# A change to a kernel

A Trainium2 kernel in raw Bass. Each change is traced through the code before it is run; then its result is given, and at the end why.

## The inputs

The reference program's inputs, by name, type and shape:

~~~text
x: float32 [6250, 128]
src: int32 [100000]
dst: int32 [100000]
edge_attr_128: float32 [100000, 128]
edge_type_8: int32 [100000]
L0_gnn_W: float32 [128, 128]
L0_gnn_b: float32 [128]
L0_gnn_We: float32 [128, 128]
L0_gnn_be: float32 [128]
L1_gnn_q_w: float32 [128, 128]
L1_gnn_q_b: float32 [128]
L1_gnn_k_w: float32 [128, 128]
L1_gnn_v_w: float32 [128, 128]
L1_gnn_out_w: float32 [128, 128]
L1_gnn_out_b: float32 [128]
L1_gnn_g1: float32 [128]
L1_gnn_b1: float32 [128]
L1_gnn_lin1_w: float32 [512, 128]
L1_gnn_lin1_b: float32 [512]
L1_gnn_lin2_w: float32 [128, 512]
L1_gnn_lin2_b: float32 [128]
L1_gnn_g2: float32 [128]
L1_gnn_b2: float32 [128]
L2_gnn_W1: float32 [8, 128, 256]
L2_gnn_root1: float32 [128, 256]
L2_gnn_b1: float32 [256]
L2_gnn_W2: float32 [8, 256, 128]
L2_gnn_root2: float32 [256, 128]
L2_gnn_b2: float32 [128]
L3_gnn_Wq: float32 [128, 128]
L3_gnn_bq: float32 [128]
L3_gnn_Wk: float32 [128, 128]
L3_gnn_bk: float32 [128]
L3_gnn_Wv: float32 [128, 128]
L3_gnn_bv: float32 [128]
L3_gnn_Wskip: float32 [128, 128]
L3_gnn_bskip: float32 [128]
L3_gnn_Wgate: float32 [256, 128]
L3_gnn_Wfuse: float32 [128, 128]
~~~

## The kernel

This version passes the check below. Parts that the changes do not touch are left out, as marked.

~~~python
from contextlib import ExitStack
import concourse.bass as bass
from concourse import mybir
P = 128
D = 128
N = 6250
E = 100000
NW = 50
NP = NW * P
REST = N - (N // P) * P
LASTW = N // P
T = 832
TB = 7
TA = TB * P
EP, EC = 125, E // 125
RELS = 8
HS = 8
S = 16
NS = T // S
# ... lines 20 to 30 left out
class Chain:
    def __init__(self, eng, sem):
        self.eng, self.sem, self.n = eng, sem, 0
    def step(self, ins):
        ins.then_inc(self.sem, 1)
# ... lines 36 to 50 left out
def windows_of(nc, g, engine, first, count=4, at=TA, top=NW - 1):
    _, values = nc.values_load_multi_w_load_instructions(
        g.rows[0:1, bass.ds(first + at, count)], engines=(engine,), min_val=0, max_val=top,
        skip_runtime_bounds_check_because="tile_tables clamps every entry to this range")
    return values
# ... lines 56 to 64 left out
class Stage:
# ... lines 66 to 71 left out
    def sb(self, name, shape, dt=F32):
        return self.ctx.enter_context(self.nc.sbuf_tensor(f"{self.name}_{name}", shape, dt))
    def ps(self, name, shape=(P, 512), dt=F32):
        return self.ctx.enter_context(self.nc.psum_tensor(f"{self.name}_{name}", list(shape), dt))
def survey(nc, g, sem, a):
# ... lines 77 to 79 left out
    with Stage(nc, "sv") as st:
# ... lines 81 to 83 left out
        dsti, part = st.sb("dsti", [EP, EC], I32), st.sb("part", [EP, EC], I32)
# ... lines 85 to 100 left out
        pf, ps = st.ps("pf"), st.ps("ps")
# ... lines 102 to 107 left out
        with nc.Block() as block:
# ... lines 109 to 127 left out
            def _(pool):
                nc.gpsimd.iota(g.iota_i[:, :], [[1, P]], base=0, channel_multiplier=0).then_inc(made, 1)
                nc.gpsimd.iota(g.tile_i[:, :], [[P, TB]], base=0, channel_multiplier=1).then_inc(made, 1)
# ... lines 131 to 159 left out
            def _(dve):
# ... lines 161 to 185 left out
                nc.vector.tensor_copy(digit[:, :], part[:, :]).then_inc(digits, 1)
# ... lines 187 to 252 left out
def tables(nc, g, sem, a, early, scratch):
# ... lines 254 to 258 left out
    with Stage(nc, "od") as od:
        si, part = g.sources, od.sb("part", [EP, EC], I32)
# ... lines 261 to 264 left out
    with Stage(nc, "tb") as st:
# ... lines 266 to 275 left out
        ps = st.ps("ps")
# ... lines 277 to 285 left out
        slot, turn_of = {}, {}
# ... lines 287 to 289 left out
        with nc.Block() as block:
            @block.sync
            def _(sp):
# ... lines 293 to 299 left out
                sp.dma_start(g.rows[:, :], g.rows_d).then_inc(out, 16)
# ... lines 301 to 307 left out
                sp.dma_start(view(g.keys_d.tensor, P + T * P, [[P, 1], [1, P]]), pads[:, :]).then_inc(kept, 16)
# ... lines 309 to 313 left out
                for k in range(K):
# ... lines 315 to 318 left out
                    sp.dma_start(g.node_d[k * 5 * P:(k + 1) * 5 * P, :].rearrange("(w p) f -> p w f", p=P),
                                 hn[:, slot[k], :, :]).then_inc(hn_out[slot[k]], 16)
                for b in range(4):
                    sp.wait_ge(hn_out[b], 16 * len([k for k in range(K) if slot[k] == b]))
# ... lines 323 to 332 left out
            def _(act):
# ... lines 334 to 359 left out
                for k in BY_ACT:
                    if turn_of[k]:
                        act.wait_ge(hn_out[slot[k]], 16 * turn_of[k])
# ... lines 363 to 383 left out
            def _(dve):
# ... lines 385 to 393 left out
                for i in range(GR):
# ... lines 395 to 397 left out
                    nc.vector.tensor_tensor(low[:, i % 2, :, :], lo[:, cols].unsqueeze(1).broadcast_to([EP, P, W]),
                                            lows[:, :, :], ALU.is_equal).then_inc(built, 1)
                    nc.vector.tensor_tensor(high[:, i % 2, :, :], hi[:, cols].unsqueeze(1).broadcast_to([EP, NW, W]),
                                            highs[:, :, :], ALU.is_equal).then_inc(built, 1)
# ... lines 402 to 428 left out
                nc.vector.tensor_scalar(nsrc[:, :], ps[:, 0:NW], 1.0, None, ALU.max).then_inc(asked, 1)
# ... lines 430 to 435 left out
                for k in range(K):
                    if k not in BY_ACT:
                        if turn_of[k]:
                            dve.wait_ge(hn_out[slot[k]], 16 * turn_of[k])
# ... lines 440 to 471 left out
def sort_edges(nc, g, sem, src, dst, etype, attr):
    LO, HI = P, NW
    S = 4
    with Stage(nc, "so") as st:
        pay = st.sb("pay", [EP, EC, 4], I32)
        flat = st.sb("flat", [EP, 3, EC], I32)
        part = st.sb("part", [EP, EC], I32)
        digit, mask, run, pos, ones = (st.sb(k, [EP, EC]) for k in ("digit", "mask", "run", "pos", "ones"))
        posi = st.sb("posi", [EP, EC], I32)
        count, total, base = (st.sb(k, [EP, P]) for k in ("count", "total", "base"))
        before = st.sb("before", [EP, EP])
        pay_s, idx_s = st.sb("pay_s", [EP, S, 4], I32), st.sb("idx_s", [EP, S], I32)
        frow = st.sb("frow", [EP, S, D])
        ps, pb = st.ps("ps"), st.ps("pb")
# ... lines 486 to 490 left out
        with nc.Block() as block:
# ... lines 492 to 569 left out
            def _(pool):
                with pool.If(pool.value_load(g.unsorted[0:1, 0:1], min_val=0, max_val=E) > 0):
                    nc.gpsimd.iota(pay[:, :, 3:4], [[1, EC], [0, 1]], base=0, channel_multiplier=EC).then_inc(staged, 1)
# ... lines 573 to 713 left out
def gather_nodes(nc, g, sem, name, table, index, coef, weights, biases, scale, queries):
    R = 32
    G = 4
    B = 6
    V = 4
    with Stage(nc, name) as st:
        rows = st.sb("rows", [P, R, D])
        sel = st.sb("sel", [P, V, G, P])
        ps = [st.ps(f"ps{b}") for b in range(B)]
        nodes = Nodes(nc, g, sem, st, name, weights, biases, False, scale, queries)
        gathered = [sem(f"{name}_g{r}") for r in range(R // G)]
        sel_made, summed, added = sem(name + "_sel"), sem(name + "_summed"), sem(name + "_added")
        with nc.Block() as block:
            @block.gpsimd
            def _(pool):
                for t in range(MOST):
                    n = t // G
                    if t >= R and t % G == 0:
                        pool.wait_ge(summed, t - R + G)
                    pool.indirect_dma_start(rows[:, t % R, :], None, table, bass.IndirectOffsetOnAxis(index[:, t:t + 1], 0)) \
                        .then_inc(gathered[n % (R // G)], 16)
# ... lines 735 to 745 left out
            def _(act):
                act.wait_ge(nodes.ready, 1)
                for k in range(NW):
                    act.wait_ge(added, min(S * (k + 3) + 12, T))
# ... lines 750 to 753 left out
            def _(pe):
                pe.wait_ge(nodes.ready, 1)
                for t in range(T):
                    n, i, r = t // G, t // S, t % S
                    if t % G == 0:
                        pe.wait_ge(sel_made, n + 1)
                        if t < MOST:
                            pe.wait_ge(gathered[n % (R // G)], 16 * (G * (n // (R // G)) + min(G, MOST - t)))
                    if t % 2 == 0 and t >= B:
                        pe.wait_ge(added, t - B + 2)
                    nc.tensor.matmul(ps[t % B][:, 0:D], sel[:, n % V, t % G, :], rows[:, t % R, :],
                                     start=True, stop=True).then_inc(summed, 1)
# ... lines 766 to 773 left out
            def _(dve):
                windows = []
                def make_sel(n):
                    if n >= V:
                        dve.wait_ge(summed, G * (n - V + 1))
                    for s in range(G):
                        t = n * G + s
                        ins = nc.vector.tensor_scalar(sel[:, n % V, s, :], g.iota[:, :], g.dloc[:, t:t + 1],
                                                      coef[:, t:t + 1], ALU.is_equal, ALU.mult)
                    ins.then_inc(sel_made, 1)
                def add(t):
                    if t % S == 0:
                        windows[:] = windows_of(nc, g, mybir.EngineType.DVE, t, S)
                    x = nodes.x_of(windows[t % S])
                    if t % 2 == 0:
                        dve.wait_ge(summed, t + 2)
                    if t >= 1:
                        dve.wait_ge(added, t)
                    nc.vector.tensor_tensor(x, x, ps[t % B][:, 0:D], ALU.add).then_inc(added, 1)
# ... lines 793 to 811 left out
def gather_first(nc, g, sem, a, queries, own):
    R = 16
    G = 4
    B = 4
    H = 8
# ... lines 817 to 820 left out
    DVE_, ACT_, SP_ = mybir.EngineType.DVE, mybir.EngineType.Activation, mybir.EngineType.SP
    with Stage(nc, "l0e") as st:
        rows = st.sb("rows", [P, R, 2 * D])
        sel = st.sb("sel", [P, 2, G, P])
# ... lines 825 to 829 left out
        deg, both, part, more, has = (st.sb("deg", [P, 1]), st.sb("both", [P, 2]), st.sb("part", [P, 2]), st.sb("more", [P, 1]),
# ... lines 831 to 838 left out
        ps = [st.ps(f"ps{b}") for b in range(B)]
        pzt, pz, ph, pv = st.ps("pzt"), st.ps("pz"), st.ps("ph"), st.ps("pv")
        gathered = [sem(f"l0e_g{r}") for r in range(R)]
        loaded = [sem(f"l0e_a{r}") for r in range(R)]
# ... lines 843 to 856 left out
        with nc.Block() as block:
            @block.gpsimd
            def _(pool):
                for t in range(T):
                    if t >= R and t % G == 0:
                        pool.wait_ge(summed, t - R + G)
                    pool.indirect_dma_start(rows[:, t % R, 0:D], None, table,
                                            bass.IndirectOffsetOnAxis(g.src_i[:, t:t + 1], 0)).then_inc(gathered[t % R], 16)
            @block.sync
            def _(sp):
# ... lines 867 to 881 left out
                def steps(features):
                    def rows_of(i):
                        first = windows_of(nc, g, SP_, R * i, R, 0, E - P)
                        for r in range(R):
                            e0 = first[r]
                            reach(sp, summed, R * (i - 1) + r + 1)
                            sp.dma_start(rows[:, r, D:2 * D], features[bass.ds(e0, P), :]).then_inc(loaded[r], 16)
# ... lines 889 to 915 left out
            def _(act):
                def widen(n, b):
                    act.wait_ge(chosen, n + 1)
                    reach(act, summed, G * (n - 1))
                    nc.scalar.copy(sel[:, b, :, :], narrow[:, b, :, :].rearrange("p n t -> p t n")).then_inc(widened, 1)
                def scale_sums(k):
# ... lines 922 to 926 left out
                    nc.scalar.activation(ndst[:, :], part[:, 0:1], ACT.Sqrt).then_inc(rooted0, 1)
                    nc.scalar.activation(z[:, 1, :], acc[:, bass.ds(v * W0 + D, D)], ACT.Copy,
                                         scale=part[:, 0:1]).then_inc(scaled0, 1)
# ... lines 930 to 995 left out
            def _(pe):
                def tile(i, r):
# ... lines 998 to 1003 left out
                    nc.tensor.matmul(ps[r % B][:, 2 * D:W0], sel[:, r // G % 2, r % G, :], of_rel[:, r // G % 2, r % G, :],
                                     start=True, stop=True).then_inc(summed, 1)
# ... lines 1006 to 1053 left out
            def _(dve):
                c = Chain(dve, dv)
                def add(t, s, w):
                    dve.wait_ge(summed, t + 1)
                    reach(dve, added, t)
                    one = acc[:, bass.ds(w * W0, W0)]
                    nc.vector.tensor_tensor(one, one, ps[s][:, 0:W0], ALU.add).then_inc(added, 1)
                def choose(n, b):
# ... lines 1062 to 1066 left out
                    nc.vector.tensor_tensor(
                        of_rel[:, b, :, :], g.rel[:, bass.ds(G * n, G)].unsqueeze(2).broadcast_to([P, G, RELS]),
                        g.iota[:, 0:RELS].unsqueeze(1).broadcast_to([P, G, RELS]), ALU.is_equal).then_inc(chosen, 1)
                def group(t0, ws=None):
                    if ws is None:
                        ws = windows_of(nc, g, DVE_, t0)
                    for s in range(G):
                        add(t0 + s, s, ws[s])
                def count(k, v):
                    reach(dve, scaled0, 2 * k)
                    reach(dve, rooted0, k)
                    base = 5 * k
                    nc.vector.tensor_reduce(deg[:, :], acc[:, bass.ds(v * W0 + 2 * D, RELS)], X, ALU.add).then_inc(degreed_step, 1)
                    dve.wait_ge(degreed_step, base + 1)
                    nc.vector.tensor_scalar(both[:, 0:1], deg[:, :], 1.0, None, ALU.max).then_inc(degreed_step, 1)
                    nc.vector.tensor_scalar(both[:, 1:2], deg[:, :], 1.0, None, ALU.add).then_inc(degreed_step, 1)
                    nc.vector.tensor_scalar(has[:, :], deg[:, :], 0.0, None, ALU.is_gt).then_inc(degreed_step, 1)
                    dve.wait_ge(degreed_step, base + 4)
                    nc.vector.reciprocal(part[:, :], both[:, :]).then_inc(degreed_step, 1)
                    dve.wait_ge(degreed_step, base + 5)
                    nc.vector.tensor_scalar(more[:, :], part[:, 1:2], 1.0, None, ALU.add).then_inc(degreed, 1)
# ... lines 1088 to 1122 left out
                def steps(i, tiles=True, more=True):
                    v5, v4, v3 = ranked(i)
                    if tiles:
                        ws = windows_of(nc, g, DVE_, R * i - G, R)
# ... lines 1127 to 1166 left out
def after_first(nc, g, sem):
    W0 = 2 * D + RELS
    acc3 = g.acc0[:, :].rearrange("p (w f) -> p w f", f=W0)
    with Stage(nc, "l0b") as st:
        pc = st.ps("pc")
        dv, restored, lined = (sem("l0b_" + k) for k in ("dv", "restored", "lined"))
        with nc.Block() as block:
            @block.tensor
            def _(pe):
                pe.wait_ge(restored, 1)
                nc.tensor.matmul(pc[:, 0:NS], g.ones[0:1, :], g.dloc[0:1, 0:T:S], start=True, stop=True).then_inc(lined, 1)
            @block.vector
            def _(dve):
                c = Chain(dve, dv)
                late = slice((TB - 1) * P, TB * P)
                nc.vector.tensor_copy(g.dloc[:, late], g.late[:, 0, :]).then_inc(restored, 1)
# ... lines 1183 to 1190 left out
class Outputs:
    H = 2
# ... lines 1193 to 1225 left out
    def store(self, sp, k):
# ... lines 1227 to 1236 left out
        rows = min(P, N - v * P)
        sp.wait_ge(self.done, k + 1)
        sp.dma_start(self.out[v * P:v * P + rows, :], self.res[0:rows, k % 2, :]).then_inc(self.sent, 16)
    def land(self, sp):
        sp.wait_ge(self.sent, 16 * self.EACH)
    def share(self, act, k):
# ... lines 1243 to 1247 left out
        for h in range(self.H):
            at = h * (D // self.H)
            act.nop(nofuse=True)
            ins = nc.scalar.activation(self.z[:, at:at + D // self.H], self.acc[:, self.part(v, at, D // self.H)],
                                       ACT.Copy, scale=self.den[:, h:h + 1])
        ins.then_inc(self.evened, 1)
    def part(self, v, at, n):
# ... lines 1255 to 1305 left out
    def weigh(self, dve, k):
        dve.wait_ge(self.apart, k + 1)
        if k >= 1:
            dve.wait_ge(self.done, k)
        self.nc.vector.scalar_tensor_tensor(self.diff[:, 1, :], self.gates[:, 0, :], 1.0, self.diff[:, 0, :],
                                            ALU.add, ALU.mult).then_inc(self.weighed, 1)
# ... lines 1312 to 1318 left out
def attention_edges(nc, g, sem, name, heads, queries, first, acc, aw, outputs=None):
    HD = D // heads
    G = 4
    GS = S // G
    R = 48
    RG = R // G
    V = 4
    own = 2 * heads if first else heads
    late = outputs is not None
    LAG = 7
    TB3 = 512 // aw
    NB = 2 if late else 3
    with Stage(nc, name) as st:
        o = outputs(st) if late else None
        rows = g.xh[:, 0:R * 2 * D].rearrange("p (r f) -> p r f", f=2 * D)
# ... lines 1334 to 1336 left out
        sel = st.sb("sel", [P, V, G, P])
# ... lines 1338 to 1360 left out
        ps = [st.ps(f"ps{b}") for b in range(NB)]
# ... lines 1362 to 1373 left out
        def slot(t):
            return ps[t // TB3 % NB][:, t % TB3 * aw:(t % TB3 + 1) * aw]
        with nc.Block() as block:
            @block.gpsimd
            def _(pool):
                for t in range(MOST):
                    n = t // G
                    if t >= R and t % G == 0:
                        pool.wait_ge(weighted, n - RG + 1)
                    pool.indirect_dma_start(rows[:, t % R, :], None, g.pair_d,
                                            bass.IndirectOffsetOnAxis(g.src_i[:, t:t + 1], 0)).then_inc(gathered[n % RG], 16)
            @block.sync
            def _(sp):
# ... lines 1387 to 1390 left out
                for s in range(NS):
# ... lines 1392 to 1404 left out
                    if late and s >= LAG + 2:
                        o.store(sp, s - LAG - 2)
                        o.fetch(sp, s - LAG)
                if late:
                    for k in range(NS - LAG - 2, o.EACH):
# ... lines 1410 to 1414 left out
            def _(pe):
                held = {}
                def look_up(n):
                    if n % GS == 0:
                        held["ws"] = windows_of(nc, g, mybir.EngineType.PE, n * G, S)
                    ws = held["ws"][n % GS * G:n % GS * G + G]
                    pe.wait_ge(widened, n // GS + 1)
                    if n >= 2:
                        pe.wait_ge(used, n - 1)
                    for i in range(G):
                        mm = nc.tensor.matmul(pq[n % 2][:, i * D:(i + 1) * D], wide[:, n // GS % 2, n % GS * G + i, :],
                                              queries[:, bass.ds(ws[i] * D, D)], start=True, stop=True)
                    mm.then_inc(looked, 1)
                def turn_scores(b):
                    pe.wait_ge(reduced, GS * (b + 1))
# ... lines 1430 to 1445 left out
                def turn_weights(b):
                    pe.wait_ge(expd, b + 1)
                    if b >= 2:
                        pe.wait_ge(weighted, GS * (b - 1))
# ... lines 1450 to 1454 left out
                def spread_alpha(b):
                    pe.wait_ge(diagd, b + 1)
                    if b >= 2:
                        pe.wait_ge(factored, b - 1)
                        pe.wait_ge(taken, b - 1)
                        pe.wait_ge(weighted, GS * (b - 1))
                    nc.tensor.matmul(pw[b % 2][:, 2 * P:2 * P + 2 * HS], g.ones[0:HS, :], diag[:, :],
                                     start=True, stop=True).then_inc(alpha_spread, 1)
                def sum_up(t):
                    n = t // G
                    if t % G == 0:
                        pe.wait_ge(weighted, n + 1)
                        pe.wait_ge(beside, n + 1)
                        pe.wait_ge(sel_made, n + 1)
                    if t >= TB3 * NB and t % TB3 == 0:
                        pe.wait_ge(added, t - TB3 * (NB - 1))
                    nc.tensor.matmul(slot(t), sel[:, n % V, t % G, :], ve[:, n % V, t % G, :],
                                     start=True, stop=True).then_inc(summed, 1)
# ... lines 1473 to 1477 left out
                for s in range(NS + 3):
                    b, z, y, k = s - 1, s - 2, s - 3, s - LAG
                    has_a, has_b, has_z, has_y, has_k = s < NS, 0 <= b < NS, 0 <= z < NS, y >= 0, late and k >= 0
                    if has_b:
                        turn_scores(b)
                    if has_a:
                        look_up(GS * s + 2)
# ... lines 1485 to 1489 left out
                    if has_a:
                        look_up(GS * s + 3)
# ... lines 1492 to 1498 left out
                    if s < NS - 1:
                        look_up(GS * s + 4)
# ... lines 1501 to 1505 left out
                    if s < NS - 1:
                        look_up(GS * s + 5)
# ... lines 1508 to 1518 left out
                if late:
                    for k in range(NS + 3 - LAG, o.EACH):
# ... lines 1521 to 1524 left out
            def _(act):
                def widen(s):
                    act.wait_ge(selt_made, s + 1)
                    if s >= 2:
                        act.wait_ge(looked, GS * (s - 1))
# ... lines 1530 to 1543 left out
                def take_weights(b):
                    act.wait_ge(ex_turned, b + 1)
                    act.wait_ge(alpha_spread, b + 1)
                    if b >= 2:
                        act.wait_ge(beside, GS * (b - 1))
                    kinds = 2 if first else 1
                    nc.scalar.copy(weights[:, b % 2, 0:kinds, :, :], px[b % 2][:, 0:kinds, :, :]).then_inc(taken, 1)
                def put_beside(n):
                    b = n // GS
                    act.wait_ge(taken, b + 1)
                    if n >= V:
                        act.wait_ge(summed, G * (n - V + 1))
                    k = n % GS * G
                    if first:
                        ins = nc.scalar.copy(ve[:, n % V, :, D:].rearrange("p i (k h) -> p i k h", k=2),
                                             weights[:, b % 2, :, k:k + G, :].rearrange("p k i h -> p i k h"))
                    else:
                        ins = nc.scalar.copy(ve[:, n % V, :, D:], weights[:, b % 2, 0, k:k + G, 0:heads])
                    ins.then_inc(beside, 1)
                act.wait_ge(set_up, 1)
                widen(0)
                for s in range(NS + 3):
                    b, z, y, k = s - 1, s - 2, s - 3, s - LAG
                    if late and k >= 1:
                        o.squash(act, k - 1)
                    if y >= 0:
                        put_beside(GS * y + 3)
                    if 0 <= z < NS:
                        for j in range(3):
                            put_beside(GS * z + j)
                    if s + 1 < NS:
# ... lines 1575 to 1579 left out
                    if 0 <= b < NS:
                        exps(b)
                        take_weights(b)
                if late:
                    o.squash(act, NS + 2 - LAG)
                    for k in range(NS + 3 - LAG, o.EACH):
# ... lines 1586 to 1590 left out
            def _(dve):
                windows = {}
                def make_selt(s):
                    dve.wait_ge(local_in[s % 2], 16 * (s // 2 + 1))
                    if s >= 2:
                        dve.wait_ge(widened, s - 1)
                    nc.vector.tensor_scalar(selt[:, s % 2, :, :].rearrange("p s e -> p (s e)"), local[:, s % 2, :],
                                            g.tile_f[:, 0:1], None, ALU.is_equal).then_inc(selt_made, 1)
                def make_sel(n):
                    if n >= V:
                        dve.wait_ge(summed, G * (n - V + 1))
                    nc.vector.tensor_tensor(sel[:, n % V, :, :], g.iota[:, :].unsqueeze(1).broadcast_to([P, G, P]),
                                            g.dloc[:, n * G:(n + 1) * G].unsqueeze(2).broadcast_to([P, G, P]),
                                            ALU.is_equal).then_inc(sel_made, 1)
                def product(n):
# ... lines 1606 to 1610 left out
                    nc.vector.tensor_tensor(prod[:, n % 2, :, :], pq[n % 2][:, :].rearrange("p (s f) -> p s f", f=D),
                                            rows[:, r:r + G, D:], ALU.mult).then_inc(used, 1)
                def reduce(n):
                    s, j = n // GS, n % GS
# ... lines 1615 to 1692 left out
                def scale_lead(b):
                    ws = windows_of(nc, g, mybir.EngineType.DVE, b * S)
                    windows.update({b * S + i: ws[i] for i in range(G)})
                    dve.wait_ge(factored, b + 1)
                    if b >= 1:
                        dve.wait_ge(added, S * b)
                    part = acc[:, bass.ds(ws[0] * aw, D)].rearrange("p (h d) -> p h d", h=heads)
                    nc.vector.tensor_tensor(part, part, factor[:, 0:heads].unsqueeze(2).broadcast_to([P, heads, HD]),
                                            ALU.mult).then_inc(scaled, 1)
                    part = acc[:, bass.ds(ws[0] * aw + D, own)]
                    nc.vector.tensor_tensor(part, part, factor[:, 0:own], ALU.mult).then_inc(scaled, 1)
                def weigh(n):
                    k, r = n % GS * G, n % RG * G
                    dve.wait_ge(taken, n // GS + 1)
                    if n >= V:
                        dve.wait_ge(summed, G * (n - V + 1))
                    nc.vector.tensor_tensor(ve[:, n % V, :, 0:D].rearrange("p s (h d) -> p s h d", h=heads),
                                            rows[:, r:r + G, 0:D].rearrange("p s (h d) -> p s h d", h=heads),
                                            px[n // GS % 2][:, 0, k:k + G, 0:heads].unsqueeze(3).broadcast_to([P, G, heads, HD]),
                                            ALU.mult).then_inc(weighted, 1)
                def add(t):
                    if t not in windows:
                        ws = windows_of(nc, g, mybir.EngineType.DVE, t)
                        windows.update({t + i: ws[i] for i in range(G)})
                    w = windows.pop(t)
                    dve.wait_ge(summed, min(T, t // TB3 * TB3 + TB3))
                    if t % S == 0:
                        dve.wait_ge(scaled, 2 * (t // S) + 2)
                    if t >= 1:
                        dve.wait_ge(added, t)
                    part = acc[:, bass.ds(w * aw, aw)]
                    nc.vector.tensor_tensor(part, part, slot(t), ALU.add).then_inc(added, 1)
# ... lines 1725 to 1729 left out
                make_selt(0)
                if late:
                    o.prepare(dve)
                for s in range(NS + 3):
                    b, z, y, k = s - 1, s - 2, s - 3, s - LAG
                    has_a, has_b, has_z, has_y, has_k = s < NS, 0 <= b < NS, 0 <= z < NS, y >= 0, late and k >= 0
                    if has_a:
                        product(GS * s)
                    if has_k:
                        dve.wait_ge(added, S * y + 8)
                        o.cap(dve, k)
                    if has_y:
                        weigh(GS * y + 3)
# ... lines 1743 to 1745 left out
                    if has_a:
                        reduce(GS * s)
# ... lines 1748 to 1751 left out
                    if has_z:
                        make_factor(z)
                        make_sel(GS * z)
# ... lines 1755 to 1757 left out
                    if has_a:
                        product(GS * s + 1)
                    if has_z:
                        weigh(GS * z)
                    if s + 1 < NS:
                        make_selt(s + 1)
# ... lines 1764 to 1767 left out
                    if has_a:
                        reduce(GS * s + 1)
                    if has_z:
                        make_sel(GS * z + 1)
# ... lines 1772 to 1776 left out
                    if has_a:
                        product(GS * s + 2)
                    if has_z:
                        weigh(GS * z + 1)
                    if has_b:
                        pick(b)
                    if has_k and k >= 1:
                        o.weigh(dve, k - 1)
                    if has_a:
                        reduce(GS * s + 2)
                    if has_b:
                        pick_sum(b)
                    if has_z:
                        make_sel(GS * z + 2)
# ... lines 1791 to 1797 left out
                    if has_a:
                        product(GS * s + 3)
                    if has_b:
                        take_top(b)
                    if has_z:
                        weigh(GS * z + 2)
# ... lines 1804 to 1807 left out
                    if has_a:
                        reduce(GS * s + 3)
                    if has_z:
                        make_sel(GS * z + 3)
                        for i in range(4, 8):
                            add(S * z + i)
                if late:
                    dve.wait_ge(added, T)
                    for k in range(NS + 2 - LAG, o.EACH):
                        if k >= NS + 3 - LAG:
# ... lines 1818 to 1820 left out
                        o.weigh(dve, k)
                        o.finish(dve, k)
def layer1(nc, g, sem, a, queries, own):
    H = 8
    AW = D + 2 * H
    K = FF // P
    G = 4
# ... lines 1828 to 1832 left out
    with Stage(nc, "l1") as st:
        with Stage(nc, "l1acc") as sacc:
# ... lines 1835 to 1839 left out
            with Stage(nc, "l1d") as sd:
# ... lines 1841 to 1853 left out
                ps = [sd.ps(f"ps{b}") for b in range(8)]
                pt, po, pw = ps[0:2], ps[2:4], ps[4:7]
                pz, pf = ps[0:RZ], ps[RZ:8]
# ... lines 1857 to 1859 left out
                (dv, ready, expd, coefs, weighted, summed, wt, wc, turned, moved, mixed, taken, spread, rooted, scaled,
                 x1_ready, hidden, biased, leaked, fused, added, last_scaled, normed, back, left) = (
                    sem("l1d_" + k) for k in (
                        "dv", "ready", "exp", "coefs", "weighted", "summed", "wt", "wc", "turned", "moved", "mixed",
                        "taken", "spread", "rooted", "scaled", "x1", "hidden", "biased", "leaked", "fused", "added",
# ... lines 1865 to 1876 left out
                with nc.Block() as block:
# ... lines 1878 to 1937 left out
                    def _(pe):
                        pe.wait_ge(ob_in, 32)
                        nc.tensor.transpose(pw[0][:, 0:D], oraw[:, :], g.ident[:, :]).then_inc(wt, 1)
                        def turn(k):
                            lo, hi = of_group(k)
                            pe.wait_ge(summed, k + 1)
# ... lines 1944 to 1975 left out
                        def narrow(i):
                            if i >= 2:
                                pe.wait_ge(added, i - 1)
# ... lines 1979 to 2002 left out
                    def _(dve):
                        c = Chain(dve, dv)
                        c.step(nc.vector.tensor_scalar(none[:, :], g.deg[:, :], 0.0, FAR, ALU.is_equal, ALU.mult))
# ... lines 2006 to 2023 left out
                        def add_own(k):
# ... lines 2025 to 2027 left out
                            nc.vector.tensor_tensor(acc3[:, lo:hi, 0:D], acc3[:, lo:hi, 0:D], v3[:, lo:hi, :],
                                                    ALU.add).then_inc(summed, 1)
# ... lines 2030 to 2034 left out
                        def count(part, k, lo, hi, sem_, need):
                            dve.wait_ge(sem_, need)
                            ins = nc.vector.bn_stats(part[:, k, :], yt[:, lo:min(hi, N)])
                            ins.then_inc(dv, 1)
                            c.n = c.n + 1
                        def spread_of(b, part):
                            dve.wait_ge(dv, c.n)
                            c.step(nc.vector.bn_aggr(norm[:, b, 0:2], part[:, :, :].rearrange("p k s -> p (k s)")))
# ... lines 2043 to 2052 left out
                        for k in range(NG + 3):
# ... lines 2054 to 2059 left out
                            if 0 <= k - 3 < NG:
                                count(part1, k - 3, (k - 3) * G * D, (k - 2) * G * D, taken, k - 2)
# ... lines 2062 to 2064 left out
                        def widen_in(i):
                            if i >= 3:
                                dve.wait_ge(added, i - 2)
# ... lines 2068 to 2075 left out
                        def add_in(i):
                            dve.wait_ge(fused, i + 1)
                            dve.wait_ge(x1_ready, i + 1)
                            nc.vector.scalar_tensor_tensor(yt[:, i * CH:(i + 1) * CH], pf[i % 2][:, 0:CH], vec[:, 2:3],
                                                           x1[:, i % 3, :], ALU.add, ALU.add).then_inc(added, 1)
                        widen_in(0)
                        for i in range(NCH + 2):
# ... lines 2083 to 2087 left out
                            if 0 <= i - 1 < NCH:
                                add_in(i - 1)
                            if 0 <= i - 2 < NCH:
                                count(part2, i - 2, (i - 2) * CH, (i - 1) * CH, added, i - 1)
                        spread_of(1, part2)
                        scale_of(1, vec[:, 3:4], vec[:, 4:5]).then_inc(last_scaled, 1)
                        dve.wait_ge(x_in, 16)
                        for k in range(NG):
                            dve.wait_ge(back, k + 1)
                            nc.vector.tensor_tensor(g.x[:, cols(k)[0]], g.x[:, cols(k)[0]], pz[k % 4][:, 0:cols(k)[1]],
                                                    ALU.add).then_inc(left, 1)
# ... lines 2099 to 2116 stand in the diff
        px = pt[:, HID + D:HID + 2 * D]
        w, root, bias = st.sb("w", [P, 2, RELS, D]), st.sb("root", [P, 2, D]), st.sb("bias", [P, D])
        hc, ht = st.sb("hc", [P, HID]), st.sb("ht", [P, 2, HID])
        w_own, b_own = st.sb("w_own", [P, HID]), st.sb("b_own", [P, 2])
        xc, xt = st.sb("xc", [P, D]), st.sb("xt", [P, D])
        msg = st.sb("msg", [P, 2, RELS * D])
        gathered = [sem(f"{name}_g{r}") for r in range(R)]
        local_in = [sem(f"{name}_local{b}") for b in range(2)]
        dv, split, selt_made, counted, marked, weighed, coef_made, sel_made, summed, added = (
            sem(f"{name}_{k}") for k in ("dv", "split", "selt", "counted", "marked", "weighed", "coef", "sel", "summed",
                                         "added"))
        ld, picked, turned, moved, rooted, mult, taken, biased, rtaken, own_out, own_turned, own_moved = (
# ... lines 2129 to 2134 stand in the diff
                for t in range(MOST):
                    if t >= R and t % G == 0:
                        pool.wait_ge(summed, t - R + G)
                    pool.indirect_dma_start(rows[:, t % R, :], None, table,
                                            bass.IndirectOffsetOnAxis(index[:, t:t + 1], 0)).then_inc(gathered[t % R], 16)
            @block.sync
            def _(sp):
                def store(k):
                    v = window_of(nc, g, mybir.EngineType.SP, k)
                    sp.wait_ge(taken, 2 * k + 2)
                    sp.dma_start(g.msg2_d[bass.ds(v * P, P), :], msg[:, k % 2, :]).then_inc(stored[k % 2], 16)
                for s in range(NS):
# ... lines 2147 to 2160 left out
                    if s >= LAG + 3:
                        store(s - LAG - 3)
                for k in range(NS - LAG - 3, NW):
# ... lines 2164 to 2167 left out
            def _(act):
                for k in range(NW):
                    v = window_of(nc, g, mybir.EngineType.Activation, k)
                    nc.scalar.copy(xc[:, :], g.h[:, bass.ds(v * D, D)]).then_inc(own_out, 1)
                    act.wait_ge(added, tiles_before(k))
# ... lines 2173 to 2191 left out
            def _(pe):
                def count(s, k0, k1):
                    pe.wait_ge(selt_made, s + 1)
                    if s >= 1 and k0 == 0:
                        pe.wait_ge(weighed, s)
                    for k in range(k0, k1):
                        if k % G == 0:
                            ws = windows_of(nc, g, mybir.EngineType.PE, s * S + k)
                        mm = nc.tensor.matmul(pn[:, k * K3:(k + 1) * K3], selt[:, s % 2, k, :],
                                              counts[:, bass.ds(ws[k % G] * K3, K3)], start=True, stop=True)
                    if k1 == S:
                        mm.then_inc(counted, 1)
# ... lines 2204 to 2220 left out
                    for j in range(2):
                        mm = nc.tensor.matmul(pr, ht[:, k % 2, j * P:(j + 1) * P], root[:, j, :],
                                              start=(j == 0), stop=(j == 1))
                    mm.then_inc(rooted, 1)
                def multiply(k, b):
                    pe.wait_ge(taken, 2 * k + b)
                    for j in range(2):
                        mm = nc.tensor.matmul(pm[:, :], ht[:, k % 2, j * P:(j + 1) * P],
                                              w[:, j, 4 * b:4 * b + 4, :].rearrange("p r o -> p (r o)"),
                                              start=(j == 0), stop=(j == 1))
# ... lines 2231 to 2248 stand in the diff
                        turn_own(s - LAG)
                    if s >= LAG and k == 12:
                        turn(s - LAG)
                    if s >= LAG + 1 and k == 2:
                        multiply_root(s - LAG - 1)
                        multiply(s - LAG - 1, 0)
                    if s >= LAG + 1 and k == 5:
                        multiply(s - LAG - 1, 1)
                for k in range(NS - LAG - 1, NW):
                    if k >= NS - LAG:
# ... lines 2259 to 2264 left out
            def _(dve):
                c = Chain(dve, dv)
                def make_selt(s):
                    dve.wait_ge(local_in[s % 2], 16 * (s // 2 + 1))
                    if s >= 2:
                        dve.wait_ge(counted, s - 1)
                    nc.vector.tensor_scalar(selt[:, s % 2, :, :].rearrange("p s e -> p (s e)"), local[:, s % 2, :],
                                            g.tile_f[:, 0:1], None, ALU.is_equal).then_inc(selt_made, 1)
                def mark(s):
                    if s >= 1:
                        dve.wait_ge(weighed, s)
                    nc.vector.tensor_tensor(of_rel[:, :, :],
                                            g.rel[:, s * S:(s + 1) * S].unsqueeze(2).broadcast_to([P, S, K3]),
                                            g.third[:, :, :].rearrange("p k r -> p (k r)").unsqueeze(1)
                                            .broadcast_to([P, S, K3]), ALU.is_equal).then_inc(marked, 1)
                def weigh(s):
                    dve.wait_ge(counted, s + 1)
                    dve.wait_ge(marked, s + 1)
                    if s >= 1:
                        dve.wait_ge(coef_made, s)
                    nc.vector.tensor_tensor(of_cnt[:, :, :], pn[:, 0:S * K3].rearrange("p (s r) -> p s r", s=S),
                                            of_rel[:, :, :], ALU.mult).then_inc(weighed, 1)
# ... lines 2287 to 2298 stand in the diff
                    nc.vector.tensor_tensor(xv, xv, bias[:, :], ALU.add).then_inc(biased, 1)
                    dve.wait_ge(rooted, k + 1)
                    dve.wait_ge(biased, k + 1)
                    nc.vector.tensor_tensor(xv, xv, pr, ALU.add).then_inc(rtaken, 1)
                c3 = counts[:, :].rearrange("p (w k r) -> p w k r", k=3, r=RELS)
                c.step(nc.vector.tensor_scalar(inv[:, :, :], g.count[:, :].rearrange("p (w f) -> p w f", f=RELS),
                                               1.0, None, ALU.max))
                c.step(nc.vector.reciprocal(inv[:, :, :], inv[:, :, :]))
                for k in range(3):
                    c.step(nc.vector.tensor_copy(c3[:, :, k, :], inv[:, :, :]))
                    if k < 2:
# ... lines 2310 to 2349 stand in the diff
    with Stage(nc, "l2") as st:
        acc = st.sb("acc", [P, NW * HID])
        with Stage(nc, "l2a") as s1:
            W = 5
            K = NW // W
            x3 = g.x[:, :].rearrange("p (w f) -> p w f", f=D)
            w = s1.sb("w", [P, RELS, HID])
            ht = s1.sb("ht", [P, 2, D])
            msg = s1.sb("msg", [P, 2, RELS * HID])
            total, less = s1.sb("total", [P, NW]), s1.sb("less", [P, NW])
            var, rstd, shift = s1.sb("var", [P, NW]), s1.sb("rstd", [P, NW]), s1.sb("shift", [P, NW])
            junk = s1.sb("junk", [P, W, D])
            pt = [s1.ps("pt0"), s1.ps("pt1")]
            pm = s1.ps("pm", (P, 4, 512))
# ... lines 2364 to 2477 left out
def layer3(nc, g, sem, a, out):
    H = 2
    AW = D + H
    with Stage(nc, "l3") as st:
        acc = st.sb("acc", [P, NW * AW])
        with Stage(nc, "l3t") as tables:
            queries = tables.sb("queries", [P, NP])
            gather_nodes(nc, g, sem, "l2f", g.msg2_d.rearrange("n (r f) -> (n r) f", r=RELS), g.msg_i, g.coef,
# ... lines 2486 to 2492 left out
def gnn_stack(nc, a, out):
    with ExitStack() as ctx:
        sem = Semaphores(nc)
        def sb(name, shape, dt=F32):
            return ctx.enter_context(nc.sbuf_tensor(name, shape, dt))
        g = Held()
        g.iota_i, g.tile_i = sb("iota_i", [P, P], I32), sb("tile_i", [P, TB], I32)
        g.iota, g.tile_f = sb("iota", [P, P]), sb("tile_f", [P, TB])
# ... lines 2501 to 2504 left out
        g.dloc, g.rel, g.coef = sb("dloc", [P, TA]), sb("rel", [P, TA]), sb("coef", [P, TA])
# ... lines 2506 to 2509 left out
        g.rows = sb("rows", [1, 2 * TA + P], I32)
        g.deg = sb("deg", [P, NW])
        g.count = sb("count", [P, NW * RELS])
        g.rows_d = nc.dram_tensor("rows_d", (1, 2 * TA + P), I32, kind="Internal").ap()
        g.keys_d = nc.dram_tensor("keys_d", (P + T * P + P,), F32, kind="Internal").ap()
# ... lines 2515 to 2517 left out
        g.local_d = nc.dram_tensor("local_d", (T * P,), BF16, kind="Internal").ap()
        g.mask_d = nc.dram_tensor("mask_d", (T * HS, 4 * P), BF16, kind="Internal").ap()
        g.ends_d = nc.dram_tensor("ends_d", (2, TA), F32, kind="Internal").ap()
        g.identb = sb("identb", [P, P], BF16)
        g.lead, g.rest = sb("lead", [P, NS]), sb("rest", [P, NS])
# ... lines 2523 to 2569 left out
~~~

## The check

Each version is built for the chip and then run in the instruction-level simulator with its race detector on. The run must end, and the outputs must be finite and agree with the reference within bounds. A version can fail by a data race, a semaphore race, a deadlock, NaN or inf, wrong values, a read of memory that it has not written, or a refusal by the build. The simulator fills memory that was never written with NaN and refuses most reads of bytes that still belong to an earlier tile. The race detector takes semaphore waits and drains, with what follows from them, as order. Queue order serves between TensorE's matmuls and transposes, except in the row-tile case below; on another engine it does not order a compute instruction's write after an earlier compute instruction's read, whatever the distance. It also counts as data races, when nothing orders them, two engines on one PSUM bank and 32-partition quadrant, reads included; two matmuls from different row tiles of one tiling mode into one bank and quadrant; and two Pool instructions in which different Q7 cores both read or both write the same 16 partitions, the cores being counted from each operand's start partition. A wait on an engine's compute instruction covers its earlier compute instructions. Most reads of SBUF or PSUM bytes last written under another tensor's name are refused, padding included.

## Change 1, to the kernel above

~~~diff
--- before.py
+++ after.py
@@ -2099,18 +2099,20 @@
 def gather_relations(nc, g, sem, name, table, index, width, acc, a):
     R = 16
     G = 4
-    B = 5
+    GS = S // G
+    B = 10
+    V = 4
     LAG = 3
     K3 = 3 * RELS
     with Stage(nc, name) as st:
         rows = st.sb("rows", [P, R, width])
-        sel = st.sb("sel", [P, 2, G, P])
+        sel = st.sb("sel", [P, V, G, P])
         local = st.sb("local", [P, 2, S * P], BF16)
         selt = st.sb("selt", [P, 2, S, P], BF16)
         counts = st.sb("counts", [P, NW * K3], BF16)
         inv = st.sb("inv", [P, NW, RELS])
         of_rel, of_cnt = st.sb("of_rel", [P, S, K3]), st.sb("of_cnt", [P, S, K3])
-        ps = [st.ps(f"ps{b}") for b in range(B)]
+        ps = [st.ps(f"ps{b}") for b in range(B // 2)]
         pn = st.ps("pn")
         pt, pm = st.ps("pt"), st.ps("pm")
         pr = pt[:, HID:HID + D]
@@ -2129,6 +2131,8 @@
             sem(f"{name}_{k}") for k in ("ld", "picked", "turned", "moved", "rooted", "mult", "taken", "biased", "rtaken",
                                          "own_out", "own_turned", "own_moved"))
         stored = [sem(f"{name}_stored{b}") for b in range(2)]
+        def slot(t):
+            return ps[t // 2 % (B // 2)][:, t % 2 * width:(t % 2 + 1) * width]
         with nc.Block() as block:
             @block.gpsimd
             def _(pool):
@@ -2231,18 +2235,21 @@
                     mm.then_inc(mult, 1)
                 pe.wait_ge(split, 1)
                 count(0, 0, S)
+                count(1, 0, S)
                 for t in range(T):
                     s, k = t // S, t % S
                     if t % G == 0:
                         pe.wait_ge(sel_made, t // G + 1)
-                    if t >= B:
-                        pe.wait_ge(added, t - B + 1)
+                    if t >= B and t % 2 == 0:
+                        pe.wait_ge(added, t - B + 2)
                     if t < MOST:
                         pe.wait_ge(gathered[t % R], 16 * (t // R + 1))
-                    nc.tensor.matmul(ps[t % B][:, 0:width], sel[:, t // G % 2, t % G, :], rows[:, t % R, :],
+                    nc.tensor.matmul(slot(t), sel[:, t // G % V, t % G, :], rows[:, t % R, :],
                                      start=True, stop=True).then_inc(summed, 1)
-                    if s + 1 < NS and k in (7, 11):
-                        count(s + 1, 0 if k == 7 else 8, 8 if k == 7 else S)
+                    if s + 2 < NS and k == 15:
+                        count(s + 2, 0, 8)
+                    if 1 <= s and s + 1 < NS and k == 3:
+                        count(s + 1, 8, S)
                     if s >= LAG and k == 8:
                         if s == LAG:
                             pe.wait_ge(ld, 128)
@@ -2287,12 +2294,22 @@
                 def make_coef(s):
                     dve.wait_ge(weighed, s + 1)
                     nc.vector.tensor_reduce(g.coef[:, s * S:(s + 1) * S], of_cnt[:, :, :], X, ALU.add).then_inc(coef_made, 1)
+                def make_sel(n):
+                    if n >= V:
+                        dve.wait_ge(summed, G * (n - V + 1))
+                    dve.wait_ge(coef_made, n // GS + 1)
+                    for j in range(G):
+                        t = n * G + j
+                        ins = nc.vector.tensor_scalar(sel[:, n % V, j, :], g.iota[:, :], g.dloc[:, t:t + 1],
+                                                      g.coef[:, t:t + 1], ALU.is_equal, ALU.mult)
+                    ins.then_inc(sel_made, 1)
                 def add(t, w):
-                    dve.wait_ge(summed, t + 1)
+                    if t % 2 == 0:
+                        dve.wait_ge(summed, t + 2)
                     if t >= 1:
                         dve.wait_ge(added, t)
                     part = acc[:, bass.ds(w * width, width)]
-                    nc.vector.tensor_tensor(part, part, ps[t % B][:, 0:width], ALU.add).then_inc(added, 1)
+                    nc.vector.tensor_tensor(part, part, slot(t), ALU.add).then_inc(added, 1)
                 def add_root(k):
                     v = window_of(nc, g, mybir.EngineType.DVE, k)
                     xv = g.x[:, bass.ds(v * D, D)]
@@ -2310,40 +2327,31 @@
                         c.step(nc.vector.tensor_tensor(inv[:, :, :], inv[:, :, :], c3[:, :, k, :], ALU.subtract))
                 nc.vector.engine_nop().then_inc(split, 1)
                 make_selt(0)
-                mark(0)
-                weigh(0)
-                make_coef(0)
+                make_selt(1)
+                for s in range(2):
+                    mark(s)
+                    weigh(s)
+                    make_coef(s)
+                make_sel(0)
+                make_sel(1)
                 for n in range(T // G):
-                    s, q = n // (S // G), n % (S // G)
-                    if n >= 1:
-                        ws = windows_of(nc, g, mybir.EngineType.DVE, (n - 1) * G)
-                    if n >= 2:
-                        dve.wait_ge(summed, (n - 1) * G)
-                    if q == 0:
-                        dve.wait_ge(coef_made, s + 1)
+                    s, q = n // GS, n % GS
+                    if s + 2 < NS and q == 2:
+                        make_selt(s + 2)
+                    if s >= 1 and s + 1 < NS and q == 1:
+                        weigh(s + 1)
+                        make_coef(s + 1)
+                    if n + 2 < T // G:
+                        make_sel(n + 2)
+                    ws = windows_of(nc, g, mybir.EngineType.DVE, n * G)
                     for j in range(G):
-                        t = n * G + j
-                        ins = nc.vector.tensor_scalar(sel[:, n % 2, j, :], g.iota[:, :], g.dloc[:, t:t + 1],
-                                                      g.coef[:, t:t + 1], ALU.is_equal, ALU.mult)
-                        if j == G - 1:
-                            ins.then_inc(sel_made, 1)
-                        if n >= 1:
-                            add(t - G, ws[j])
-                    if s + 1 < NS:
-                        if q == 0:
-                            make_selt(s + 1)
-                        elif q == 1:
-                            mark(s + 1)
-                        elif q == 3:
-                            weigh(s + 1)
-                            make_coef(s + 1)
+                        add(n * G + j, ws[j])
+                    if s + 2 < NS and q == 3:
+                        mark(s + 2)
                     if s > LAG and q == 2:
                         if s == LAG + 1:
                             dve.wait_ge(ld, 128)
                         add_root(s - LAG - 1)
-                ws = windows_of(nc, g, mybir.EngineType.DVE, T - G)
-                for j in range(G):
-                    add(T - G + j, ws[j])
                 for k in range(NS - LAG - 1, NW):
                     add_root(k)
 def layer2(nc, g, sem, a):
~~~

### Trace

1. The diff, in order.
 - Constants: `GS = S // G` = 4, `B` 5→10, `V = 4`. `sel` goes from 2 to 4 slots, 2 × 4 × 128 × 4 = 4096 more bytes per partition. `ps` is made `B // 2` = 5 times, so still 5 banks.
 - New `slot(t)`: bank `t // 2 % 5`, column half `t % 2`.
 - PE: `count(1, 0, S)` up front; `added` waits at even `t` only; `sel` index modulo `V`; the `count` calls move to k = 15 and k = 3.
 - DVE: new `make_sel`, and `add` waits on `summed` once per pair.
 - DVE main loop: `make_selt`, `mark`, `weigh` and `make_coef` are re-timed, and `add` now takes group n instead of n - 1, ahead of `add_root`.

2. PSUM banks. Five `ps`, plus `pn`, `pt`, `pm`: 8 before and after. For width 128 a pair takes columns 0..255 of 512; width 256 would just fit. Each product uses `start=True, stop=True`. Per the Trainium skill's PSUM page, `first_mm` clears bits of the bank but not data, so tile t + 1 leaves tile t's sums in place.

3. Can PE write a bank while DVE reads it? At t = 10 PE waits `added` ≥ 10 - 10 + 2 = 2, so tiles 0 and 1 of bank 0 are out. At t = 400 it waits for 392, covering tiles 390 and 391, the former tenants. At t = 830 it waits for 822, covering 820 and 821. On the other side, `dve.wait_ge(summed, t + 2)` at even t holds the reader until both halves are written; t = 830 asks for 832 = T. The odd tile follows its even one in the same DVE queue, with `added` chained. No bank conflict in `ps`.

4. `sel` slots. `make_sel(4)` waits `summed` ≥ 4, which covers group 0; `make_sel(207)` waits for 816, covering group 203. The PE reader waits `sel_made` ≥ t // 4 + 1, incremented on the group's last instruction, and a wait covers the earlier ones. Closed.

5. Coefficients. `make_sel(n + 2)` at q = 2 needs `coef_made` ≥ s + 2. For s = 0 the preamble made two. For s = 1 `make_coef(2)` runs at q = 1, giving 3. At s = 50, `make_coef(51)` gives 52. `mark(s + 2)` at q = 3 waits `weighed` ≥ s + 2, met at q = 1 of the same s; `weigh` waits `coef_made` before overwriting `of_cnt`. The order marked, weighed, coef_made runs 0..51 without gaps.

6. `count`. The hook after tile 16s + 3 finishes `count(s + 1, 8, S)`; `weigh(s + 1)` at n = 4s + 1 waits for it. Before it DVE needs only `summed` 16s + 4, reached by the tile before the hook. The first half at k = 15 waits `weighed` ≥ s + 2 and `selt_made` ≥ s + 3, both from DVE groups 4s + 1 and 4s + 2, which need PE only up to tile 16s + 11. No cycle. `pn` is therefore written only after DVE has read it.

7. `make_selt(s + 2)` waits `counted` ≥ s + 1, long met, and the local load. SP issues that load after `store(s - 5)` by the printed order, whose `taken` follows PE's `multiply(s - 5, 1)` at tile 16(s - 1) + 5. That lies behind DVE's position. The lines for the load itself are left out; the printed part gives no cycle.

8. `add_root`, which moved relative to the adds. It reads `pr`, a slice of `pt`: `tensor_tensor(xv, xv, pr, ALU.add).then_inc(rtaken, 1)`. It is called for window s - 4 at q = 2. Formerly group n = 4s + 2 ended with tiles through 16s + 7 added. Now `add(n * G + j, ws[j])` first takes tiles 16s + 8 to 16s + 11. At s = 4, n = 18, these are tiles 72..75, and only then `add_root(0)`.
 `add(72)` waits `summed` ≥ 74, so tile 73 must be issued and done.

9. What does PE do between tiles 72 and 73? With s = 4, k = 8 the hook after tile 72's matmul calls `turn_own(s - LAG)` = `turn_own(1)`. Its body is in left-out lines. `px = pt[:, HID + D:HID + 2 * D]` and the names `xc`, `xt`, `own_turned` point to a transpose of `xc` into `px`. That is the same bank as `pr`, and a 128-wide output covers all four quadrants. The Trainium skill's PSUM page says two engines on one bank and quadrant collide even at disjoint columns.

10. Does turning window 1 therefore have to wait for `add_root(0)`? `multiply_root(0)` fills `pr` in the hook after tile 66 (s = 4, k = 2). In the version that passes, `add_root(0)` came on DVE after `sel` of group 18 and the adds through tile 71. Of DVE, tile 72 there needed only `sel_made` 19 and `added` 68, both before `add_root(0)` in DVE order. So neither of those waits orders the `pr` read before the `px` write.
 ACT's visible lines give no such order either: `own_out` follows the copy of `xc`, and `added` increments precede the `pr` read. Since the detector accepted that version, some wait met by the end of `turn_own(1)` must prove the `pr` read complete, most likely `rtaken` ≥ 1, on PE directly or through ACT. This is an inference from the bank sharing, not a printed line.

11. With that wait kept, as its lines are not in the diff: PE stands in `turn_own(1)` until `rtaken` = 1. DVE stands at `add(72)` until `summed` = 74, while `summed` is 73. `add_root(0)` is behind `add(72)` in the DVE queue, and tile 73 is behind `turn_own(1)` in the PE queue. ACT and Pool can release neither: only PE increments `summed` and only `add_root` increments `rtaken`. The old order needed `summed` ≤ 72 before `add_root(0)`, reached before the hook. The pairwise wait is not decisive: even `summed` ≥ t + 1 would stop at `add(73)`.

12. Could the wait be absent? Then `px` would be written against DVE's read of `pr` in one bank, a race, and the passing version would already have shown it. `turn(s - LAG)` at k = 12 comes after tile 76, beyond what group 18 asks for, so it alone would not block.

13. Weighing. Slots, banks and coefficients close by their waits. The remaining fault is the cycle at s = 4 between `turn_own(1)` and `add(72)`, certain on every schedule if the inferred `rtaken` dependence holds. The forecast is a hang; the residual doubt is the unprinted body of `turn_own`.

Verdict before the run: it deadlocks (chance of passing: 14 in 100).

### Result

The version deadlocked.

~~~text
DeadlockException: Deadlock detected!
simulate(): machine quiescent with 16 timeline(s) still parked — deadlock:
  Core 0: PE waits for DVE, DVE waits for PE.
  The program has branches, so an instruction said to be still to come may never run.
  Core 0: PE is stuck at I-49684 (Matmult, kernel.py:2213): l2e_rtaken (Sem151) is 0 and must be >= 1. DVE I-60674 (TensorTensor, kernel.py:2319) would add 1, but comes 14 instructions after I-60628, where DVE is stuck; 49 more instructions would add to it.
  Core 0: DVE is stuck at I-60628 (EventSemaphore, just before kernel.py:2312): l2e_summed (Sem141) is 73 and must be >= 74. PE I-49686 (Matmult, kernel.py:2247) would add 1, but
~~~

## Trying a fix

Steps 8 to 11 found this cycle: PE is parked on `l2e_rtaken` 0 of 1, likely in `turn_own(1)`, and DVE on `l2e_summed` 73 of 74 at `add(72)`, ahead of `add_root(0)`. The root add must precede its group's adds; the message is cut.

~~~diff
--- before.py
+++ after.py
@@ -2344,4 +2344,8 @@
                     if n + 2 < T // G:
                         make_sel(n + 2)
+                    if s > LAG and q == 2:
+                        if s == LAG + 1:
+                            dve.wait_ge(ld, 128)
+                        add_root(s - LAG - 1)
                     ws = windows_of(nc, g, mybir.EngineType.DVE, n * G)
                     for j in range(G):
@@ -2349,8 +2353,4 @@
                     if s + 2 < NS and q == 3:
                         mark(s + 2)
-                    if s > LAG and q == 2:
-                        if s == LAG + 1:
-                            dve.wait_ge(ld, 128)
-                        add_root(s - LAG - 1)
                 for k in range(NS - LAG - 1, NW):
                     add_root(k)
~~~

`add_root(0)` now follows the adds through tile 71 and precedes `add(72)`. Its `rooted` comes from the hook after tile 66, so it needs nothing behind `turn_own(1)`. The same holds up to s = 51. The remaining risk is `turn` after tile 16s + 12: if the left-out `tiles_before` asks for 16s + 13 adds, the paired wait in `add` blocks; 16s + 12 is reached. A left-out wait on SP could also surface. Chance of passing: 85 in 100.

The patched version passed the check.

The run confirms the new order through s = 51 and the tail, and that `tiles_before` asks for no more than is reached; the patched version was not run on a chip. The patch cures the fault. It gives up the group's adds ahead of `add_root`. "The root add must precede" is too strong: the printed `k == 8` hook could call `turn_own` after tile 16s + 11 (not run). That PE stands in `turn_own(1)` follows from `summed` at 73 and the printed `k == 8` hook; the wait on `rtaken`, which the message places at line 2213, is in left-out lines.

## Why change 1 failed

The deciding rule comes from the code: two queues deadlock when each stands at a wait whose increment lies further on in the other. Before the change, group n of DVE added the tiles of group n - 1, so that lag of one group kept every count asked for ahead of `add_root` within what PE reaches before the hook. A chip would hang too (not run); the Trainium skill's page on debugging hangs lists unsatisfiable semaphore waits as a cause.

The trace in hindsight. The real cause was reached; step 11 decided it.

Two statements are false. Step 5, "met at q = 1 of the same s", fails at s = 0, where the preamble's second `weigh` supplies `weighed` = 2. Step 6, "both from DVE groups 4s + 1 and 4s + 2", fails at s = 0 in the same way.

Steps 9 and 10 inferred the body of `turn_own` and its wait; the failing run confirms a PE wait on `rtaken` and settles step 12's doubt. Step 7 placed the local load by guess, as its lines are left out; the patched version ended, so no cycle through that load stood behind the first fault.

To carry over. When a change moves a consumer's waits on a producer ahead of other instructions in its queue, recount the producer's progress that each later instruction there now needs, and compare it with every hook where the producer itself waits for that instruction.
